# A change to a kernel

A Trainium2 kernel in Tile for eight cores. Each change is traced through the code before it is run; then its result is given, and at the end why.

## The inputs

From the reference program:

~~~python
kernel_name = 'mk_prb_d1_jaxref_r4_78d7f6'
_drawn_inputs = setup_float32
def setup_float32(seed: int=0):
    np.random.seed(seed)
    _w = jnp.asarray
    def _L0_attn_setup():
        import jax, jax.numpy as jnp
        import numpy as np
        D_MODEL = 256
        D_STATE = 16
        D_CONV = 4
        EXPAND = 2
        D_INNER = D_MODEL * EXPAND
        B_SZ = 2
        SEQ = 1024
        key = jax.random.key(0)
        ks = jax.random.split(key, 11)
        rn = lambda i, shape, scale=1.0: jax.random.normal(ks[i], shape, jnp.float32) * scale
        return {'x': rn(0, (B_SZ, SEQ, D_MODEL)), 'W_in': rn(1, (D_MODEL, D_INNER), D_MODEL ** (-0.5)), 'b_in': rn(2, (D_INNER,), 0.01), 'conv_w': rn(3, (D_INNER, 1, D_CONV), 0.1), 'conv_b': rn(4, (D_INNER,), 0.01), 'A': rn(5, (D_STATE, D_STATE), 0.1), 'Bp': rn(6, (D_STATE,)), 'Cp': rn(7, (D_STATE,)), 'Dp': rn(8, (1,)), 'W_out': rn(9, (D_INNER, D_MODEL), D_INNER ** (-0.5)), 'b_out': rn(10, (D_MODEL,), 0.01)}
    _L0_attn_in = _L0_attn_setup()
    def _L0_ffn_setup():
        import jax, jax.numpy as jnp
        import numpy as np
        NUM_HEADS = 16
        TOP_K = 2
        key = jax.random.key(0)
        ks = jax.random.split(key, 5)
        B, S, D, E = (4, 512, 256, 8)
        scale = 0.02
        return {'x': jax.random.normal(ks[0], (B, S, D), dtype=jnp.float32), 'W_qkv': jax.random.normal(ks[1], (D, 3 * D), dtype=jnp.float32) * scale, 'b_qkv': jnp.zeros((3 * D,), dtype=jnp.float32), 'W_gate': jax.random.normal(ks[2], (D, E), dtype=jnp.float32) * scale, 'b_gate': jnp.zeros((E,), dtype=jnp.float32), 'W_experts': jax.random.normal(ks[3], (E, D, D), dtype=jnp.float32) * scale, 'b_experts': jnp.zeros((E, D), dtype=jnp.float32)}
    _L0_ffn_in = _L0_ffn_setup()
    _d = {'L0_attn_x': _L0_attn_in['x'], 'L0_attn_W_in': _L0_attn_in['W_in'], 'L0_attn_b_in': _L0_attn_in['b_in'], 'L0_attn_conv_w': _L0_attn_in['conv_w'], 'L0_attn_conv_b': _L0_attn_in['conv_b'], 'L0_attn_A': _L0_attn_in['A'], 'L0_attn_Bp': _L0_attn_in['Bp'], 'L0_attn_Cp': _L0_attn_in['Cp'], 'L0_attn_Dp': _L0_attn_in['Dp'], 'L0_attn_W_out': _L0_attn_in['W_out'], 'L0_attn_b_out': _L0_attn_in['b_out'], 'L0_ffn_W_qkv': _L0_ffn_in['W_qkv'], 'L0_ffn_b_qkv': _L0_ffn_in['b_qkv'], 'L0_ffn_W_gate': _L0_ffn_in['W_gate'], 'L0_ffn_b_gate': _L0_ffn_in['b_gate'], 'L0_ffn_W_experts': _L0_ffn_in['W_experts'], 'L0_ffn_b_experts': _L0_ffn_in['b_experts']}
    _x0 = _d['L0_attn_x']
    _d['L0_attn_x'] = jax.random.normal(jax.random.fold_in(jax.random.key(0), 1), (8, 512, 256), dtype=_x0.dtype)
    del _x0
    return _d
def setup_float32(seed=0):
    import zlib
    import numpy as np
    out = dict(_drawn_inputs(seed))
    spreads = {'L0_ffn_b_qkv': (0.0, 0.1),
     'L0_ffn_b_gate': (0.0, 0.273),
     'L0_ffn_b_experts': (0.0, 0.361)}
    factors = {'L0_attn_b_in': 8.0, 'L0_attn_b_out': 6.082, 'L0_ffn_W_qkv': 4.433}
    for name, (base, spread) in spreads.items():
        noise = np.random.default_rng([zlib.crc32(name.encode()), seed]).standard_normal(out[name].shape)
        drawn = base * np.exp(spread * noise) if base else spread * noise
        out[name] = jnp.asarray(drawn.astype(out[name].dtype))
    for name, factor in factors.items():
        out[name] = (out[name] * factor).astype(out[name].dtype)
    return out
def setup_inputs():
    return {k: jnp.asarray(v).astype(jnp.bfloat16) for k, v in setup_float32(0).items()}
~~~

## The kernel

This version passes the check below. Lines that stand in the diff are not repeated here, as marked.

~~~python
import concourse.bass as bass
import concourse.tile as tile
from concourse import mybir
from concourse.libnrt import PhysicalAddress, get_dma_mask_from_physical, logical_to_physical_core_id
BF = mybir.dt.bfloat16
F32 = mybir.dt.float32
ALU = mybir.AluOpType
AF = mybir.ActivationFunctionType
AX = mybir.AxisListType
ENG = mybir.EngineType
ALL = ("core_a", "core_b", "hbm")
def input_shard_spec():
    return {"L0_attn_x": (ALL, None, None)}
def kernel(tc: tile.TileContext, ins: dict, outs: list) -> None:
    nc = tc.nc
# ... lines 16 to 26 stand in the diff
    ts = bass.ts
    with tc.collective(replica_groups=[list(range(8))], shared_outs=[e[:] for e in every], sems=4) as cc:
        for arm in tc.SwitchCoreId([ENG.Pool, ENG.SP], n=128):
            rank = arm.logical % 8
            base = arm.logical - rank
            dst = PhysicalAddress.from_phys(logical_to_physical_core_id(base))
            if rank == 0:
                cc.wait_entry_barrier(synchronizes=[e[:] for e in every])
                total = 0
                for r in range(1, 8):
                    m = get_dma_mask_from_physical(logical_to_physical_core_id(base + r), dst.phys)
                    total += bin(m).count("1")
                for s in range(4):
                    nc.sync.dma_start(out=out[0, ts(s, 128), :], in_=o_sb[s][:])
                    cc.wait_inc(cc.sems[s], total, acquire=[every[s][:]])
                    nc.sync.dma_start(out=out[1:8, ts(s, 128), :].rearrange("r p d -> p r d"), in_=every[s][:])
            else:
                mask = get_dma_mask_from_physical(int(arm) % 128, dst.phys)
# ... lines 45 to 50 stand in the diff
    kp = nc.dram_tensor("kp_scratch", [1, 640], BF)
    cd = nc.dram_tensor("c_scratch", [32, 128], BF)
    x = ins["L0_attn_x"]
    x_sb = cp.tile([128, 4, 256], BF, name="x_sb")
    xv = x[0, :, :].rearrange("(s p) d -> p s d", p=128)
    nc.sync.dma_start(out=x_sb[:, 0:2, :], in_=xv[:, 0:2, :])
    nc.scalar.dma_start(out=x_sb[:, 2:4, :], in_=xv[:, 2:4, :])
    a_bf = cp.tile([16, 32], BF, name="a_bf")
    A = ins["L0_attn_A"]
    nc.scalar.dma_start(out=a_bf[:, 0:16], in_=A[:, :])
    nc.scalar.dma_start(out=a_bf[:, 16:32], in_=A[:, :].rearrange("i j -> j i"))
    wqkv = cp.tile([128, 2, 768], BF, name="wqkv")
    wv = ins["L0_ffn_W_qkv"][:, :].rearrange("(c p) n -> p c n", p=128)
    nc.sync.dma_start(out=wqkv[:, :, 0:512], in_=wv[:, :, 0:512])
    bq_bf = cp.tile([128, 6], BF, name="bq_bf")
    nc.sync.dma_start(out=bq_bf[:], in_=ins["L0_ffn_b_qkv"][:].rearrange("(c p) -> p c", p=128))
    bc_bf = cp.tile([16, 2], BF, name="bc_bf")
    nc.sync.dma_start(out=bc_bf[:, 0:1], in_=ins["L0_attn_Bp"][:].unsqueeze(1))
    nc.sync.dma_start(out=bc_bf[:, 1:2], in_=ins["L0_attn_Cp"][:].unsqueeze(1))
    nc.sync.dma_start(out=wqkv[:, :, 512:768], in_=wv[:, :, 512:768])
    wones = cp.tile([128, 512], BF, name="wones")
    V.memset(wones[:], 1.0)
    ones = wones[:, 0:128]
    dum = cp.tile([128, 1], F32, name="dum")
    V.memset(dum[:], 0.0)
    zk = cp.tile([1, 128], BF, name="zk")
    V.memset(zk[:], 0.0)
    eps = cp.tile([128, 1], F32, name="eps")
    V.memset(eps[:], 1e-5)
    S.activation(out=dum[:], in_=dum[:], func=AF.Sqrt)
    ident = cp.tile([128, 128], BF, name="ident")
    P.affine_select(out=ident[:], in_=ones, pattern=[[-1, 128]], base=0, channel_multiplier=1,
                    compare_op=ALU.is_equal, fill=0.0)
    wg = cp.tile([128, 2, 8], BF, name="wg")
    P.dma_start(out=wg[:], in_=ins["L0_ffn_W_gate"][:, :].rearrange("(c p) n -> p c n", p=128))
    bg = cp.tile([128, 8], BF, name="bg")
    P.dma_start(out=bg[:], in_=ins["L0_ffn_b_gate"][:].unsqueeze(0).broadcast_to([128, 8]))
    ones_f = cp.tile([128, 4, 2], F32, name="ones_f")
    P.memset(ones_f[:], 1.0)
    blk = cp.tile([128, 4, 2], F32, name="blk")
    P.affine_select(out=blk[:], in_=ones_f[:], pattern=[[-32, 4], [-16, 2]], base=0, channel_multiplier=1,
                    compare_op=ALU.is_ge, fill=0.0)
    P.affine_select(out=blk[:], in_=blk[:], pattern=[[32, 4], [16, 2]], base=15, channel_multiplier=-1,
                    compare_op=ALU.is_ge, fill=0.0)
    vext = cp.tile([128, 4, 16, 17], BF, name="vext")
    P.memset(vext[:, :, :, 16:17], 1.0)
    S0 = cp.tile([16, 32], F32, name="S0")
    X = cp.tile([16, 16], F32, name="Xall")
    Y = cp.tile([16, 32], F32, name="Yall")
    P.tensor_copy(out=X[:, 0:1], in_=bc_bf[:, 0:1])
    P.tensor_copy(out=Y[:, 0:1], in_=bc_bf[:, 1:2])
    nc.sync.dma_start(out=kp[0:1, 0:128], in_=zk[:])
    d_bf = cp.tile([1, 1], BF, name="d_bf")
    nc.sync.dma_start(out=d_bf[:], in_=ins["L0_attn_Dp"][:].unsqueeze(1))
    cw_bf = cp.tile([128, 4, 4], BF, name="cw_bf")
    nc.sync.dma_start(out=cw_bf[:], in_=ins["L0_attn_conv_w"][:, 0, :].rearrange("(c p) j -> p c j", p=128))
    cb_bf = cp.tile([128, 4, 2], BF, name="cb_bf")
    nc.sync.dma_start(out=cb_bf[:, :, 0], in_=ins["L0_attn_conv_b"][:].rearrange("(c p) -> p c", p=128))
    nc.sync.dma_start(out=cb_bf[:, :, 1], in_=ins["L0_attn_b_in"][:].rearrange("(c p) -> p c", p=128))
    win = cp.tile([128, 2, 512], BF, name="win")
    nc.sync.dma_start(out=win[:], in_=ins["L0_attn_W_in"][:, :].rearrange("(c p) n -> p c n", p=128))
    wex = cp.tile([128, 8, 2, 256], BF, name="wex")
    for e2 in range(2):
# ... lines 114 to 144 stand in the diff
    rstd = cp.tile([128, 4], F32, name="rstd")
    xn = cp.tile([128, 4, 256], BF, name="xn")
    xnT = cp.tile([128, 2, 512], BF, name="xnT")
    for h in range(2):
        for s in (2 * h, 2 * h + 1):
            V.bn_stats(out=st6[:, s, :], in_=x_sb[:, s, :])
        for s in (2 * h, 2 * h + 1):
            V.bn_aggr(out=mv[:, s, :], in_=st6[:, s, :])
        S.activation(out=rstd[:, ts(h, 2)], in_=mv[:, ts(h, 2), 1], func=AF.Sqrt, bias=eps[:])
    S.activation(out=dum[:], in_=dum[:], func=AF.Exp)
    S.activation(out=S0[:], in_=a_bf[:], func=AF.Tanh)
    for h in range(2):
        V.reciprocal(out=rstd[:, ts(h, 2)], in_=rstd[:, ts(h, 2)])
        for s in (2 * h, 2 * h + 1):
            V.tensor_scalar(out=xn[:, s, :], in0=x_sb[:, s, :], scalar1=mv[:, s, 0:1], scalar2=rstd[:, s:s + 1],
                            op0=ALU.subtract, op1=ALU.mult)
    for h in range(2):
        tp = scp.tile([128, 2, 2, 128], BF, name="tp", tag="sc")
        for si in range(2):
            for c in range(2):
                T.transpose(out=tp[:, c, si, :], in_=xn[:, h * 2 + si, ts(c, 128)], identity=ident[:])
        dummy(2 - h)
        V.tensor_copy(out=xnT[:, :, ts(h, 256)], in_=tp[:].rearrange("p c s t -> p c (s t)"))
    mk = cp.tile([128, 2], F32, name="mk")
    bq = cp.tile([128, 6], F32, name="bq")
    V.tensor_reduce(out=mk[:], in_=blk[:].rearrange("p g e -> p e g"), axis=AX.X, op=ALU.add)
    V.tensor_copy(out=bq[:], in_=bq_bf[:])
# ... lines 172 to 220 stand in the diff
    gm = cp.tile([128, 4, 8], F32, name="gm")
    gi = cp.tile([128, 4, 8], mybir.dt.uint32, name="gi")
    gf = cp.tile([128, 4, 2], F32, name="gf")
    ge = cp.tile([128, 4, 8], F32, name="ge")
    sel = cp.tile([128, 4, 2, 8], F32, name="sel")
    gs = cp.tile([128, 4], F32, name="gs")
    cmb = cp.tile([128, 8, 4], BF, name="cmb")
    io_i = cp.tile([128, 8], mybir.dt.int32, name="io_i")
# ... lines 229 to 266 stand in the diff
    P.memset(upad[:, :, 0:8], 0.0)
    P.memset(brow[:], 0.0)
    P.memset(cT[:], 0.0)
    P.memset(cT[0:32, :], 1.0)
    jrev = cp.tile([128, 128], BF, name="jrev")
    P.affine_select(out=jrev[:], in_=ones, pattern=[[1, 128]], base=-127, channel_multiplier=1,
                    compare_op=ALU.is_equal, fill=0.0)
    nc.sync.dma_start(out=brow[0:8, :], in_=ins["L0_ffn_b_experts"][:, :])
    nc.sync.dma_start(out=brow[8:9, :], in_=ins["L0_attn_b_out"][:].unsqueeze(0))
    nc.sync.dma_start(out=brow[9:10, :], in_=ins["L0_ffn_b_qkv"][512:768].unsqueeze(0))
    cw = cp.tile([128, 4, 4], F32, name="cw")
# ... lines 278 to 424 stand in the diff
~~~

## The check

Each version is built for the chip and then run in the instruction-level simulator with its race detector on. The run must end, and the outputs must be finite and agree with the reference within bounds. A version can fail by a data race, a semaphore race, a deadlock, NaN or inf, wrong values, a read of memory that it has not written, or a refusal by the build. The simulator fills memory that was never written with NaN and refuses most reads of bytes that still belong to an earlier tile. Tile gives a tile its slot at its first write; tiles of one tag take their slots in the order in which the code first writes them, while other ready work may be reordered; a deadlock over slots is found when the kernel is built.

## Change 1, to the kernel above

~~~diff
--- before.py
+++ after.py
@@ -16,11 +16,11 @@
     with (
         tc.sbuf_pool(name="const", bufs=1) as cp,
         tc.sbuf_pool(name="work", bufs=2) as wp,
-        tc.sbuf_pool(name="pt", bufs=14) as ptp,
+        tc.sbuf_pool(name="pt", bufs=64) as ptp,
         tc.psum_pool(name="sc", bufs=5) as scp,
         tc.psum_pool(name="mm", bufs=1) as mmp,
     ):
-        if True:
+        with tc.manual_schedule(engines={ENG.PE, ENG.Activation, ENG.DVE, ENG.Pool, ENG.SP}):
             o_sb, every = _body(tc, nc, ins, cp, wp, ptp, scp, mmp)
             _gather(tc, nc, outs[0], o_sb, every)
 def _gather(tc, nc, out, o_sb, every):
@@ -45,6 +45,50 @@
                 for s in range(4):
                     cc.remote_dma(every[s][:, rank - 1, :], o_sb[s][:], remote_sem=cc.sems[s],
                                   pid=dst.pnc, routing_id=dst.rid, dma_engine_mask=mask)
+POOL_CONV = (0,)
+class _Stage:
+    def __init__(self, name, engs, fn, deps, alloc, free, prio, bonus, lag):
+        self.name, self.engs, self.fn, self.deps = name, engs, fn, deps
+        self.alloc, self.free, self.prio, self.bonus, self.lag = alloc, free, prio, bonus, lag
+    def run(self):
+        self.fn(self.eng, self.bank)
+def _order(stages, clock, banks):
+    clock, banks = dict(clock), dict(banks)
+    lat = 0.12
+    done, order, todo = {}, [], list(stages)
+    holder = {h: b for b, h in banks.items() if isinstance(h, str)}
+    while todo:
+        best = None
+        for t in todo:
+            if any(d not in done for d in t.deps):
+                continue
+            bank, ready = None, 0.0
+            if t.alloc:
+                free = [(at, b) for b, at in banks.items() if not isinstance(at, str)]
+                if not free:
+                    continue
+                ready, bank = min(free)
+            for eng, cost in t.engs.items():
+                at = max([clock[eng], ready] + [done[d][0] + (lat if done[d][1] != eng else 0.06) for d in t.deps])
+                key = (at - t.bonus + (cost if len(t.engs) > 1 else 0.0) * 0.5, t.prio)
+                if at <= clock[eng] + t.bonus:
+                    key = (clock[eng], t.prio)
+                if best is None or key < best[0]:
+                    best = (key, t, eng, cost, at, bank)
+        _, t, eng, cost, at, bank = best
+        t.eng, t.bank = eng, bank
+        end = at + cost
+        clock[eng] = end
+        done[t.name] = (end + t.lag, eng)
+        if t.alloc:
+            holder[t.alloc] = bank
+            banks[bank] = t.alloc
+        if t.free:
+            banks[holder.pop(t.free)] = end + lat
+        t.at = at
+        order.append(t)
+        todo.remove(t)
+    return order
 def _body(tc, nc, ins, cp, wp, ptp, scp, mmp):
     ts = bass.ts
     V, P, S, T = nc.vector, nc.gpsimd, nc.scalar, nc.tensor
@@ -114,31 +158,12 @@
         nc.sync.dma_start(out=wex[:, ts(e2, 4), :, :],
                           in_=ins["L0_ffn_W_experts"][ts(e2, 4), :, :].rearrange("e (c p) n -> p e c n", p=128))
     wout = cp.tile([128, 4, 256], BF, name="wout")
-    def general(shape, dt=F32, tag="gen"):
-        return mmp.tile(shape, dt, name=tag, tag=tag)
-    warm = general([128, 512], tag="acc")
+    def general(shape, dt=F32, bank=0):
+        return mmp.tile(shape, dt, name=f"b{bank}", tag=f"b{bank}")
+    warm = general([128, 512], bank=2)
     def dummy(n):
         for _ in range(n):
             T.matmul(warm[:, 0:256], lhsT=ones, rhs=wones[:, 0:256], start=True, stop=True)
-    st = {"S": S0}
-    def chain(step, tag="acc"):
-        small = general([16, 64], tag=tag)
-        sc_ = st["S"]
-        PW, PT = sc_[:, 0:16], sc_[:, 16:32]
-        if step < 8:
-            T.matmul(small[:, 0:16], lhsT=PT, rhs=PW, start=True, stop=True)
-            T.matmul(small[:, 16:32], lhsT=PW, rhs=PT, start=True, stop=True)
-        n = 2 ** step if step < 4 else 2 ** (step - 4)
-        if step < 4:
-            T.matmul(small[:, 32:32 + n], lhsT=PT, rhs=X[:, 0:n], start=True, stop=True)
-        else:
-            T.matmul(small[:, 32:32 + n], lhsT=PW, rhs=Y[:, 0:n], start=True, stop=True)
-        if step < 8:
-            s2 = cp.tile([16, 32], F32, name=f"S{step + 1}")
-            V.tensor_copy(out=s2[:], in_=small[:, 0:32])
-            st["S"] = s2
-        dst = X if step < 4 else Y
-        V.tensor_copy(out=dst[:, n:2 * n], in_=small[:, 32:32 + n])
     dummy(18)
     st6 = cp.tile([128, 4, 6], F32, name="st6")
     mv = cp.tile([128, 4, 2], F32, name="mv")
@@ -172,49 +197,82 @@
     qT = [cp.tile([128, 512], BF, name=f"qT{m}") for m in range(2)]
     kT = [[cp.tile([128, 512], BF, name=f"kT{m}{e}") for e in range(2)] for m in range(2)]
     qk_ps = {}
-    def qk_mm(m):
-        ps = qk_ps[m] = (general([128, 512], tag="gen"), general([128, 512], tag="moe"))
+    def qk_mm(m, w, bank):
+        ps = qk_ps[m, w] = general([128, 512], bank=bank)
         for h in range(2):
-            for w in (1, 0):
-                for c in range(2):
-                    T.matmul(ps[w][:, ts(h, 256)], lhsT=wqkv[:, c, w * 256 + m * 128:w * 256 + (m + 1) * 128],
-                             rhs=xnT[:, c, ts(h, 256)], start=(c == 0), stop=(c == 1))
+            for c in range(2):
+                T.matmul(ps[:, ts(h, 256)], lhsT=wqkv[:, c, w * 256 + m * 128:w * 256 + (m + 1) * 128],
+                         rhs=xnT[:, c, ts(h, 256)], start=(c == 0), stop=(c == 1))
+    def bias_evac(eng, out, ps, bias):
+        if eng == "ACT":
+            S.activation(out=out, in_=ps, func=AF.Identity, bias=bias)
+        else:
+            V.tensor_scalar(out=out, in0=ps, scalar1=bias, scalar2=None, op0=ALU.add)
+    def q_evac(m, eng):
+        bias_evac(eng, qT[m][:], qk_ps[m, 0][:], bq[:, m:m + 1])
     def k_evac(m, e):
-        V.tensor_scalar(out=kT[m][e][:], in0=qk_ps[m][1][:], scalar1=bq[:, 2 + m:3 + m],
+        V.tensor_scalar(out=kT[m][e][:], in0=qk_ps[m, 1][:], scalar1=bq[:, 2 + m:3 + m],
                         scalar2=mk[:, e:e + 1], op0=ALU.add, op1=ALU.mult)
+    st = {"S": S0}
+    stages = []
+    def add(name, eng, cost, fn, deps=(), alloc=None, free=None, prio=50, bonus=0.0, lag=0.0):
+        stages.append(_Stage(name, eng if isinstance(eng, dict) else {eng: cost}, fn, tuple(deps), alloc, free, prio,
+                             bonus, lag))
     t_att = cp.tile([128, 4, 256], F32, name="t_att")
-    pts = {}
-    def batch(k):
+    pts, units, accs = {}, {}, {}
+    def scores(k):
         s, m, e = k // 4, (k // 2) % 2, k % 2
-        units = [scp.tile([128, 4, 128], F32, name="s_ps", tag="sc") for _ in range(4)]
+        for r in range(4):
+            units[k, r] = scp.tile([128, 4, 128], F32, name="s_ps", tag="sc")
         for kt in range(4):
             for r in range(4):
-                T.matmul(units[r][:, kt, :], lhsT=kT[m][e][32 * r:32 * r + 32, ts(kt, 128)],
+                T.matmul(units[k, r][:, kt, :], lhsT=kT[m][e][32 * r:32 * r + 32, ts(kt, 128)],
                          rhs=qT[m][32 * r:32 * r + 32, ts(s, 128)], start=True, stop=True)
+    def exps(k, r):
+        pt = pts[k, r] = ptp.tile([128, 4, 128], BF, name="pt")
+        S.activation(out=pt[:], in_=units.pop((k, r))[:], func=AF.Exp, scale=0.25)
+    def pv(i, e, bank):
+        m = i % 2
+        if e == 0:
+            accs[i] = general([128, 8, 17], bank=bank)
+        acc = accs[i]
         for r in range(4):
-            pt = ptp.tile([128, 4, 128], BF, name="pt")
-            S.activation(out=pt[:], in_=units[r][:], func=AF.Exp, scale=0.25)
-            pts[4 * k + r] = pt
-    def pv(i):
+            pt = pts.pop((2 * i + e, r))
+            hl = 2 * r + e
+            for kt in range(4):
+                T.matmul(acc[:, hl, :], lhsT=pt[:, kt, :], rhs=vext[:, kt, m * 8 + hl, :],
+                         start=(kt == 0), stop=(kt == 3))
+    def norm(i):
         s, m = i // 2, i % 2
-        acc = general([128, 8, 17], tag="acc")
-        for e in range(2):
-            for r in range(4):
-                pt = pts.pop(8 * i + 4 * e + r)
-                hl = 2 * r + e
-                for kt in range(4):
-                    T.matmul(acc[:, hl, :], lhsT=pt[:, kt, :], rhs=vext[:, kt, m * 8 + hl, :],
-                             start=(kt == 0), stop=(kt == 3))
+        acc = accs.pop(i)
         rc = wp.tile([128, 8], F32, name="rc")
         V.reciprocal(out=rc[:], in_=acc[:, :, 16])
         V.tensor_tensor(out=t_att[:, s, ts(m, 128)].rearrange("p (h d) -> p h d", d=16),
                         in0=acc[:, :, 0:16], in1=rc[:].unsqueeze(2).to_broadcast([128, 8, 16]), op=ALU.mult)
-    tasks = []
-    def task(cost, slot=0):
-        def deco(f):
-            tasks.append((cost, slot, f))
-            return f
-        return deco
+    add("k01", "DVE", 0.72, lambda e, b: k_evac(0, 1), free="k0", prio=5)
+    add("q1mm", "PE", 0.55, lambda e, b: qk_mm(1, 0, b), alloc="q1", prio=10)
+    add("k1mm", "PE", 0.55, lambda e, b: qk_mm(1, 1, b), alloc="k1", prio=10)
+    add("q1", {"ACT": 0.57, "DVE": 0.66}, 0, lambda e, b: q_evac(1, e), ["q1mm"], free="q1", prio=10)
+    add("k10", "DVE", 0.72, lambda e, b: k_evac(1, 0), ["k1mm"], prio=10)
+    add("k11", "DVE", 0.72, lambda e, b: k_evac(1, 1), ["k1mm", "k10"], free="k1", prio=20)
+    for k in range(16):
+        kk = ("", "k01", "k10", "k11")[k % 4]
+        deps = [kk] if kk else []
+        if (k // 2) % 2:
+            deps.append("q1")
+        if k:
+            deps.append(f"E{k - 1}.2")
+        if k == 0:
+            deps.append("start")
+        add(f"S{k}", "PE", 0.48, lambda e, b, k=k: scores(k), deps, prio=0, bonus=0.3)
+        for r in range(4):
+            add(f"E{k}.{r}", "ACT", 0.478, lambda e, b, k=k, r=r: exps(k, r), [f"S{k}"], prio=2, bonus=0.1)
+    for i in range(8):
+        for e_ in range(2):
+            deps = ["V0", "V1", f"E{2 * i + e_}.3"] + ([f"P{i}.0"] if e_ else [])
+            add(f"P{i}.{e_}", "PE", 0.43, lambda e, b, i=i, e_=e_: pv(i, e_, b), deps,
+                alloc=None if e_ else f"acc{i}", prio=31 if i < 7 else 3)
+        add(f"N{i}", "DVE", 0.35, lambda e, b, i=i: norm(i), [f"P{i}.1"], free=f"acc{i}", prio=8)
     cbc = cp.tile([128, 8, 512], BF, name="cbc")
     xc = [[cp.tile([128, 2, 256], BF, name=f"xc{h}{e}") for e in range(8)] for h in range(2)]
     g = cp.tile([128, 4, 8], F32, name="g")
@@ -229,38 +287,49 @@
     io_f = cp.tile([128, 8], F32, name="io_f")
     P.iota(io_i[:], pattern=[[1, 8]], base=0, channel_multiplier=0)
     P.tensor_copy(out=io_f[:], in_=io_i[:])
-    qk_mm(0)
-    S.activation(out=qT[0][:], in_=qk_ps[0][0][:], func=AF.Identity, bias=bq[:, 0:1])
-    k_evac(0, 0)
-    chain(0)
-    batch(0)
-    k_evac(0, 1)
-    lg = general([128, 4, 8])
-    for s in range(4):
-        for c in range(2):
-            T.matmul(lg[:, s, :], lhsT=xnT[:, c, ts(s, 128)], rhs=wg[:, c, :], start=(c == 0), stop=(c == 1))
-    V.tensor_tensor(out=g[:], in0=lg[:], in1=bg[:].unsqueeze(1).to_broadcast([128, 4, 8]), op=ALU.add)
-    chain(1)
-    for s in range(4):
-        V.max(out=gm[:, s, :], in_=g[:, s, :])
-    V.tensor_tensor(out=ge[:], in0=g[:], in1=gm[:, :, 0:1].to_broadcast([128, 4, 8]), op=ALU.subtract)
-    S.activation(out=ge[:], in_=ge[:], func=AF.Exp)
-    qk_mm(1)
-    chain(2)
-    S.activation(out=qT[1][:], in_=qk_ps[1][0][:], func=AF.Identity, bias=bq[:, 1:2])
-    k_evac(1, 0)
-    batch(1)
-    chain(3)
-    for s in range(4):
-        V.max_index(out=gi[:, s, :], in_max=gm[:, s, :], in_values=g[:, s, :])
-    V.tensor_copy(out=gf[:], in_=gi[:, :, 0:2])
-    V.tensor_tensor(out=sel[:], in0=gf[:].unsqueeze(3).to_broadcast([128, 4, 2, 8]),
-                    in1=io_f[:].unsqueeze(1).unsqueeze(1).to_broadcast([128, 4, 2, 8]), op=ALU.is_equal)
-    V.tensor_reduce(out=gs[:], in_=ge[:], axis=AX.X, op=ALU.add)
-    V.reciprocal(out=gs[:], in_=gs[:])
-    V.tensor_tensor(out=ge[:], in0=ge[:], in1=gs[:].unsqueeze(2).to_broadcast([128, 4, 8]), op=ALU.mult)
-    V.tensor_tensor(out=sel[:, :, 0, :], in0=sel[:, :, 0, :], in1=sel[:, :, 1, :], op=ALU.add)
-    V.tensor_tensor(out=cmb[:].rearrange("p e s -> p s e"), in0=ge[:], in1=sel[:, :, 0, :], op=ALU.mult)
+    def gate_mm(b):
+        lg = st["lg"] = general([128, 4, 8], bank=b)
+        for s in range(4):
+            for c in range(2):
+                T.matmul(lg[:, s, :], lhsT=xnT[:, c, ts(s, 128)], rhs=wg[:, c, :], start=(c == 0), stop=(c == 1))
+    def gate_max():
+        V.tensor_tensor(out=g[:], in0=st["lg"][:], in1=bg[:].unsqueeze(1).to_broadcast([128, 4, 8]), op=ALU.add)
+        for s in range(4):
+            V.max(out=gm[:, s, :], in_=g[:, s, :])
+        V.tensor_tensor(out=ge[:], in0=g[:], in1=gm[:, :, 0:1].to_broadcast([128, 4, 8]), op=ALU.subtract)
+    def gate_top2():
+        for s in range(4):
+            V.max_index(out=gi[:, s, :], in_max=gm[:, s, :], in_values=g[:, s, :])
+        V.tensor_copy(out=gf[:], in_=gi[:, :, 0:2])
+        V.tensor_tensor(out=sel[:], in0=gf[:].unsqueeze(3).to_broadcast([128, 4, 2, 8]),
+                        in1=io_f[:].unsqueeze(1).unsqueeze(1).to_broadcast([128, 4, 2, 8]), op=ALU.is_equal)
+        V.tensor_tensor(out=sel[:, :, 0, :], in0=sel[:, :, 0, :], in1=sel[:, :, 1, :], op=ALU.add)
+    def gate_comb():
+        V.tensor_reduce(out=gs[:], in_=ge[:], axis=AX.X, op=ALU.add)
+        V.reciprocal(out=gs[:], in_=gs[:])
+        V.tensor_tensor(out=ge[:], in0=ge[:], in1=gs[:].unsqueeze(2).to_broadcast([128, 4, 8]), op=ALU.mult)
+        V.tensor_tensor(out=cmb[:].rearrange("p e s -> p s e"), in0=ge[:], in1=sel[:, :, 0, :], op=ALU.mult)
+    def c_tr(b):
+        cps = st["cps"] = general([32, 128], BF, bank=b)
+        T.transpose(out=cps[:], in_=cmb[:].rearrange("p e s -> p (e s)"), identity=ident[:])
+    def c_out():
+        csb = cp.tile([32, 128], BF, name="csb")
+        V.tensor_copy(out=csb[:], in_=st["cps"][:])
+        nc.sync.dma_start(out=cd[:, :], in_=csb[:])
+        for h in range(2):
+            nc.sync.dma_start(out=cbc[:, :, ts(h, 256)],
+                              in_=cd[:, :].rearrange("(e h s) t -> e h (s t)", e=8, h=2)[:, h, :].unsqueeze(0)
+                              .broadcast_to([128, 8, 256]))
+        nc.sync.dma_start(out=cT[0:8, :], in_=cd[:, :].rearrange("(e s) t -> e (s t)", e=8))
+        nc.sync.dma_start(out=wout[:], in_=ins["L0_attn_W_out"][:, :].rearrange("(c p) n -> p c n", p=128))
+    add("lg", "PE", 0.35, lambda e, b: gate_mm(b), alloc="lg", prio=6)
+    add("gmax", "DVE", 0.75, lambda e, b: gate_max(), ["lg"], free="lg", prio=7)
+    add("gexp", "ACT", 0.12, lambda e, b: S.activation(out=ge[:], in_=ge[:], func=AF.Exp), ["gmax"], prio=1)
+    add("gtop", "DVE", 0.75, lambda e, b: gate_top2(), ["gmax"], prio=6)
+    add("gcmb", "DVE", 0.6, lambda e, b: gate_comb(), ["gtop", "gexp"], prio=6)
+    add("ctr", "PE", 0.15, lambda e, b: c_tr(b), ["gcmb"], alloc="cps", prio=4)
+    add("cout", "DVE", 0.15, lambda e, b: c_out(), ["ctr"], free="cps", prio=4, lag=5.9)
+    add("cbc1", "SP", 0.1, lambda e, b: None, ["cout"], lag=1.7)
     brow = cp.tile([128, 256], BF, name="brow")
     cT = cp.tile([128, 512], BF, name="cT")
     upad = cp.tile([128, 4, 520], BF, name="upad")
@@ -278,147 +347,169 @@
     cb = cp.tile([128, 4, 2], F32, name="cb")
     V.tensor_copy(out=cb[:], in_=cb_bf[:])
     V.tensor_copy(out=cw[:], in_=cw_bf[:])
-    def c_task():
-        cps = general([32, 128], BF)
-        T.transpose(out=cps[:], in_=cmb[:].rearrange("p e s -> p (e s)"), identity=ident[:])
-        csb = cp.tile([32, 128], BF, name="csb")
-        V.tensor_copy(out=csb[:], in_=cps[:])
-        nc.sync.dma_start(out=cd[:, :], in_=csb[:])
-        nc.sync.dma_start(out=cbc[:].rearrange("p e t -> p (e t)"),
-                          in_=cd[:, :].rearrange("r t -> (r t)").unsqueeze(0).broadcast_to([128, 4096]))
-        nc.sync.dma_start(out=cT[0:8, :], in_=cd[:, :].rearrange("(e s) t -> e (s t)", e=8))
-        nc.sync.dma_start(out=wout[:], in_=ins["L0_attn_W_out"][:, :].rearrange("(c p) n -> p c n", p=128))
-    def v_task(s2):
-        ps = general([128, 2, 256], tag="moe")
+    def v_mm(s2, b):
+        ps = st["v", s2] = general([128, 2, 256], bank=b)
         for si in range(2):
             for c in range(2):
                 T.matmul(ps[:, si, :], lhsT=xnT[:, c, ts(s2 * 2 + si, 128)], rhs=wqkv[:, c, 512:768],
                          start=(c == 0), stop=(c == 1))
-        V.tensor_copy(out=vext[:, 2 * s2:2 * s2 + 2, :, 0:16], in_=ps[:].rearrange("p s (h d) -> p s h d", d=16))
+    def copy(eng, out, in_):
+        if eng == "ACT":
+            S.copy(out=out, in_=in_)
+        else:
+            V.tensor_copy(out=out, in_=in_)
+    def v_evac(s2, eng):
+        copy(eng, vext[:, 2 * s2:2 * s2 + 2, :, 0:16], st["v", s2][:].rearrange("p s (h d) -> p s h d", d=16))
+    for s2 in range(2):
+        add(f"Vmm{s2}", "PE", 0.53, lambda e, b, s2=s2: v_mm(s2, b), alloc=f"V{s2}", prio=11)
+        add(f"V{s2}", {"DVE": 0.6, "ACT": 0.55}, 0, lambda e, b, s2=s2: v_evac(s2, e), [f"Vmm{s2}"], free=f"V{s2}", prio=11)
+    def chain_mm(step, b):
+        ps = st["ch"] = general([16, 64], bank=b)
+        PW, PT = st["S"][:, 0:16], st["S"][:, 16:32]
+        if step < 8:
+            T.matmul(ps[:, 0:16], lhsT=PT, rhs=PW, start=True, stop=True)
+            T.matmul(ps[:, 16:32], lhsT=PW, rhs=PT, start=True, stop=True)
+        n = 2 ** (step % 4) if step < 8 else 16
+        if step < 4:
+            T.matmul(ps[:, 32:32 + n], lhsT=PT, rhs=X[:, 0:n], start=True, stop=True)
+        else:
+            T.matmul(ps[:, 32:32 + n], lhsT=PW, rhs=Y[:, 0:n], start=True, stop=True)
+    def chain_cp(step):
+        ps = st["ch"]
+        n = 2 ** (step % 4) if step < 8 else 16
+        if step < 8:
+            s2 = st["S"] = cp.tile([16, 32], F32, name=f"S{step + 1}")
+            V.tensor_copy(out=s2[:], in_=ps[:, 0:32])
+        dst = X if step < 4 else Y
+        V.tensor_copy(out=dst[:, n:2 * n], in_=ps[:, 32:32 + n])
+    def k_mm(b):
+        st["kps"] = general([32, 16], bank=b)
+        T.matmul(st["kps"][:], lhsT=Y[:], rhs=X[:], start=True, stop=True)
+    def k_out():
+        kf = cp.tile([32, 16], F32, name="kf")
+        V.tensor_copy(out=kf[:], in_=st["kps"][:])
+        V.tensor_tensor(out=kf[0:1, 0:1], in0=kf[0:1, 0:1], in1=d_bf[:], op=ALU.add)
+        kb = cp.tile([32, 16], BF, name="kb")
+        V.tensor_scalar(out=kb[:], in0=kf[:], scalar1=0.5, scalar2=None, op0=ALU.mult)
+        nc.scalar.dma_start(out=kp[0:1, 128:640].rearrange("a (j i) -> (a j) i", i=16), in_=kb[:])
+        hk = st["hk"] = cp.tile([128, 512], BF, name="hk")
+        src = kp[0:1, 0:512]
+        nc.sync.dma_start(out=hk[:], in_=bass.AP(tensor=src.tensor, offset=1, ap=[[1, 128], [1, 512]]))
+    for i in range(9):
+        add(f"cm{i}", "PE", 0.16, lambda e, b, i=i: chain_mm(i, b), [f"cc{i - 1}"] if i else ["start"], alloc=f"ch{i}",
+            prio=1, lag=0.1)
+        add(f"cc{i}", "DVE", 0.17, lambda e, b, i=i: chain_cp(i), [f"cm{i}"], free=f"ch{i}", prio=1)
+    add("km", "PE", 0.1, lambda e, b: k_mm(b), ["cc8"], alloc="km", prio=1, lag=0.1)
+    add("ko", "DVE", 0.35, lambda e, b: k_out(), ["km"], free="km", prio=1, lag=5.2)
+    G = cp.tile([128, 512], BF, name="G")
+    def g_mm(b):
+        st["g"] = general([128, 512], bank=b)
+        T.matmul(st["g"][:], lhsT=jrev[:], rhs=st["hk"][:], start=True, stop=True)
+    add("gm", "PE", 0.27, lambda e, b: g_mm(b), ["ko"], alloc="gm", prio=35)
+    add("G", {"DVE": 0.6, "ACT": 0.5}, 0, lambda e, b: copy(e, G[:], st["g"][:]), ["gm"], free="gm", prio=12)
     yc = {}
     vc = [cp.tile([128, 512], BF, name=f"vc{c}") for c in range(4)]
     vn = cp.tile([128, 4, 512], BF, name="vn")
-    def u_task(c):
-        ps = general([128, 512])
+    yT = [cp.tile([128, 512], BF, name=f"yT{c}") for c in range(4)]
+    def u_mm(c, b):
+        ps = st["u", c] = general([128, 512], bank=b)
         for k in range(2):
             T.matmul(ps[:], lhsT=win[:, k, ts(c, 128)], rhs=xnT[:, k, :], start=(k == 0), stop=(k == 1))
-        if c < 2:
-            S.activation(out=upad[:, c, 8:520], in_=ps[:], func=AF.Identity, bias=cb[:, c, 1:2])
+    def conv_v(c, j):
+        if j == 0:
+            yc[c] = cp.tile([128, 512], F32, name=f"yconv{c}")
+            V.tensor_scalar(out=yc[c][:], in0=upad[:, c, 5:517], scalar1=cw[:, c, 0:1], scalar2=cb[:, c, 0:1],
+                            op0=ALU.mult, op1=ALU.add)
         else:
-            V.tensor_scalar(out=upad[:, c, 8:520], in0=ps[:], scalar1=cb[:, c, 1:2], scalar2=None, op0=ALU.add)
-    def conv(c, eng, steps):
-        if 0 in steps:
-            yc[c] = wp.tile([128, 512], F32, name="yconv" if eng is V else "yconvp")
-        y = yc[c]
-        if 0 in steps:
-            eng.tensor_scalar(out=y[:], in0=upad[:, c, 5:517], scalar1=cw[:, c, 0:1], scalar2=cb[:, c, 0:1],
-                              op0=ALU.mult, op1=ALU.add)
-        for j in range(1, 4):
-            if j not in steps:
-                continue
-            if eng is P:
-                t = wp.tile([128, 512], F32, name="tconv")
-                P.tensor_scalar(out=t[:], in0=upad[:, c, 5 + j:517 + j], scalar1=cw[:, c, j:j + 1], scalar2=1.0,
-                                op0=ALU.mult, op1=ALU.mult)
-                P.tensor_tensor(out=y[:] if j < 3 else vc[c][:], in0=t[:], in1=y[:], op=ALU.add)
-                continue
-            eng.scalar_tensor_tensor(out=y[:] if j < 3 else vc[c][:], in0=upad[:, c, 5 + j:517 + j],
-                                   scalar=cw[:, c, j:j + 1], in1=y[:], op0=ALU.mult, op1=ALU.add)
-    def tr_task(c):
-        ps = general([128, 4, 128], BF)
+            V.scalar_tensor_tensor(out=yc[c][:] if j < 3 else vc[c][:], in0=upad[:, c, 5 + j:517 + j],
+                                   scalar=cw[:, c, j:j + 1], in1=yc[c][:], op0=ALU.mult, op1=ALU.add)
+    def conv_p(c, j):
+        if j == 0:
+            yc[c] = cp.tile([128, 512], F32, name=f"yconv{c}")
+            P.tensor_scalar(out=yc[c][:], in0=upad[:, c, 5:517], scalar1=cw[:, c, 0:1], scalar2=cb[:, c, 0:1],
+                            op0=ALU.mult, op1=ALU.add)
+        else:
+            t = wp.tile([128, 512], F32, name="tconv")
+            P.tensor_scalar(out=t[:], in0=upad[:, c, 5 + j:517 + j], scalar1=cw[:, c, j:j + 1], scalar2=1.0,
+                            op0=ALU.mult, op1=ALU.mult)
+            P.tensor_tensor(out=yc[c][:] if j < 3 else vc[c][:], in0=t[:], in1=yc[c][:], op=ALU.add)
+    def tr_mm(c, b):
+        ps = st["t", c] = general([128, 4, 128], BF, bank=b)
         for a in range(4):
             T.transpose(out=ps[:, a, :], in_=vc[c][:, ts(a, 128)], identity=ident[:])
-        V.tensor_copy(out=vn[:, :, ts(c, 128)], in_=ps[:])
-    G = cp.tile([128, 512], BF, name="G")
-    def kfin():
-        small = general([32, 16], tag="moe")
-        T.matmul(small[:], lhsT=Y[:], rhs=X[:], start=True, stop=True)
-        kf = cp.tile([32, 16], F32, name="kf")
-        V.tensor_copy(out=kf[:], in_=small[:])
-        V.tensor_tensor(out=kf[0:1, 0:1], in0=kf[0:1, 0:1], in1=d_bf[:], op=ALU.add)
-        kb = cp.tile([32, 16], BF, name="kb")
-        V.tensor_scalar(out=kb[:], in0=kf[:], scalar1=0.5, scalar2=None, op0=ALU.mult)
-        nc.sync.dma_start(out=kp[0:1, 128:640].rearrange("a (j i) -> (a j) i", i=16), in_=kb[:])
-        hk = cp.tile([128, 512], BF, name="hk")
-        src = kp[0:1, 0:512]
-        nc.sync.dma_start(out=hk[:], in_=bass.AP(tensor=src.tensor, offset=1, ap=[[1, 128], [1, 512]]))
-        st["hk"] = hk
-    def g_task():
-        gps = general([128, 512])
-        T.matmul(gps[:], lhsT=jrev[:], rhs=st["hk"][:], start=True, stop=True)
-        V.tensor_copy(out=G[:], in_=gps[:])
-    yT = [cp.tile([128, 512], BF, name=f"yT{c}") for c in range(4)]
-    def z_task(c):
-        ps = general([128, 512])
+    def z_mm(c, b):
+        ps = st["z", c] = general([128, 512], bank=b)
         for a in range(4):
             T.matmul(ps[:, 128 * a:512], lhsT=vn[:, a, ts(c, 128)], rhs=G[:, 0:512 - 128 * a],
                      start=(a == 0), stop=(a == 3), skip_group_check=True)
-        th = wp.tile([128, 512], F32, name="th")
-        S.activation(out=th[:], in_=ps[:], func=AF.Tanh)
-        V.scalar_tensor_tensor(out=yT[c][:], in0=th[:], scalar=1.0, in1=ps[:], op0=ALU.add, op1=ALU.mult)
+    def z_tanh(c):
+        th = st["th", c] = wp.tile([128, 512], F32, name="th")
+        S.activation(out=th[:], in_=st["z", c][:], func=AF.Tanh)
+    for c in range(4):
+        pool = c in POOL_CONV
+        add(f"um{c}", "PE", 0.53, lambda e, b, c=c: u_mm(c, b), alloc=f"u{c}", prio=16 + c)
+        add(f"u{c}", {"ACT": 0.62, "DVE": 0.66}, 0,
+            lambda e, b, c=c: bias_evac(e, upad[:, c, 8:520], st["u", c][:], cb[:, c, 1:2]), [f"um{c}"],
+            free=f"u{c}", prio=16 + c)
+        for j in range(4):
+            deps = [f"u{c}"] if j == 0 else [f"cv{c}.{j - 1}"]
+            if pool:
+                add(f"cv{c}.{j}", "POOL", 0.75 if j == 0 else 2.0, lambda e, b, c=c, j=j: conv_p(c, j), deps, prio=10 + c)
+            else:
+                add(f"cv{c}.{j}", "DVE", 0.46 if j == 0 else 0.67, lambda e, b, c=c, j=j: conv_v(c, j), deps, prio=20 + c)
+        add(f"tm{c}", "PE", 0.28, lambda e, b, c=c: tr_mm(c, b), [f"cv{c}.3"], alloc=f"t{c}", prio=32)
+        add(f"t{c}", "DVE", 0.33, lambda e, b, c=c: V.tensor_copy(out=vn[:, :, ts(c, 128)], in_=st["t", c][:]),
+            [f"tm{c}"], free=f"t{c}", prio=9)
+        add(f"zm{c}", "PE", 0.66, lambda e, b, c=c: z_mm(c, b), [f"t{c}", "G"], alloc=f"z{c}", prio=34)
+        add(f"th{c}", "ACT", 0.478, lambda e, b, c=c: z_tanh(c), [f"zm{c}"], prio=1)
+        add(f"y{c}", "DVE", 0.6, lambda e, b, c=c: V.scalar_tensor_tensor(
+            out=yT[c][:], in0=st["th", c][:], scalar=1.0, in1=st["z", c][:], op0=ALU.add, op1=ALU.mult), [f"th{c}"],
+            free=f"z{c}", prio=9)
     base = [cp.tile([128, 256], F32, name=f"base{s}") for s in range(4)]
+    o_sb = [cp.tile([128, 256], BF, name=f"o_sb{s}") for s in range(4)]
+    every = [cp.tile([128, 7, 256], BF, name=f"every{s}") for s in range(4)]
     def moe_mul(h, e, eng):
-        eng.tensor_tensor(out=xc[h][e][:], in0=xnT[:, :, ts(h, 256)],
-                          in1=cbc[:, e, ts(h, 256)].unsqueeze(1).to_broadcast([128, 2, 256]), op=ALU.mult)
-    mo = {}
-    def moe_mm(s, part, last):
-        if part == 0:
-            mo[s] = general([128, 256], tag="moe")
-        half = mo[s][:]
+        (V if eng == "DVE" else P).tensor_tensor(
+            out=xc[h][e][:], in0=xnT[:, :, ts(h, 256)],
+            in1=cbc[:, e, ts(h, 256)].unsqueeze(1).to_broadcast([128, 2, 256]), op=ALU.mult)
+    def moe_mm(s, part, b):
         h, si = s // 2, s % 2
         if part == 0:
-            T.matmul(half, lhsT=cT[:, ts(s, 128)], rhs=brow[:], start=True, stop=False, skip_group_check=True)
+            st["m", s] = general([128, 256], bank=b)
+        ps = st["m", s]
         for e in range(4 * part, 4 * part + 4):
             for c in range(2):
-                T.matmul(half, lhsT=xc[h][e][:, c, ts(si, 128)], rhs=wex[:, e, c, :], start=False,
-                         stop=(last and e == 7 and c == 1), skip_group_check=True)
-        if last and part == 1:
-            V.tensor_tensor(out=base[s][:], in0=half, in1=x_sb[:, s, :], op=ALU.add)
-    def wout_mm(s, accumulate):
-        half = (mo[s] if accumulate else general([128, 256], tag="moe"))[:]
+                T.matmul(ps[:], lhsT=xc[h][e][:, c, ts(si, 128)], rhs=wex[:, e, c, :],
+                         start=(e == 0 and c == 0), stop=False)
+        if part == 1:
+            T.matmul(ps[:], lhsT=cT[:, ts(s, 128)], rhs=brow[:], start=False, stop=True)
+    def wout_mm(s, b):
+        ps = st["w", s] = general([128, 256], bank=b)
         for c in range(4):
-            T.matmul(half, lhsT=yT[c][:, ts(s, 128)], rhs=wout[:, c, :], start=(c == 0 and not accumulate),
-                     stop=(c == 3), skip_group_check=True)
-        V.tensor_tensor(out=base[s][:], in0=half, in1=x_sb[:, s, :] if accumulate else base[s][:], op=ALU.add)
-    o_sb = [cp.tile([128, 256], BF, name=f"o_sb{s}") for s in range(4)]
-    every = [cp.tile([128, 7, 256], BF, name=f"every{s}") for s in range(4)]
-    def final(s):
-        V.tensor_tensor(out=o_sb[s][:], in0=t_att[:, s, :], in1=base[s][:], op=ALU.add)
-    def muls(h, es, eng):
-        for e in es:
-            moe_mul(h, e, eng)
-    def seq(slot, *fs):
-        for f in fs:
-            task(0, slot)(f)
-    seq(1, lambda: chain(4), c_task, lambda: u_task(0), lambda: conv(0, P, range(4)), lambda: k_evac(1, 1),
-        lambda: chain(5))
-    seq(2, lambda: u_task(1), lambda: v_task(0), lambda: chain(6), lambda: conv(1, P, range(4)), lambda: v_task(1),
-        lambda: chain(7))
-    seq(3, lambda: u_task(2), lambda: chain(8, "moe"))
-    seq(4, kfin, lambda: u_task(3), lambda: conv(2, V, range(4)))
-    seq(5, lambda: conv(3, V, range(4)))
-    seq(6, lambda: tr_task(2), lambda: muls(0, range(8), V), g_task)
-    seq(7, lambda: moe_mm(0, 0, True), lambda: tr_task(3), lambda: tr_task(0))
-    seq(8, lambda: z_task(2), lambda: moe_mm(0, 1, True))
-    seq(9, lambda: muls(1, range(0, 8), P), lambda: tr_task(1), lambda: moe_mm(1, 0, True), lambda: z_task(3))
-    seq(10, lambda: z_task(0), lambda: moe_mm(1, 1, True))
-    seq(11, lambda: z_task(1), lambda: moe_mm(2, 0, False))
-    seq(12, lambda: moe_mm(2, 1, False), lambda: wout_mm(2, True), lambda: wout_mm(0, False))
-    seq(13, lambda: wout_mm(1, False), lambda: (final(0), final(1)), lambda: moe_mm(3, 0, False))
-    seq(14, lambda: moe_mm(3, 1, False), lambda: wout_mm(3, True))
-    run = 0
-    done_pv = 0
-    tasks.sort(key=lambda t: t[1])
-    for k in range(1, 16):
-        if k > 1:
-            batch(k)
-        if k >= 3 and k % 2 == 1:
-            pv(done_pv)
-            done_pv += 1
-        while run < len(tasks) and tasks[run][1] <= k:
-            tasks[run][2]()
-            run += 1
-    final(2)
-    pv(done_pv)
-    final(3)
+            T.matmul(ps[:], lhsT=yT[c][:, ts(s, 128)], rhs=wout[:, c, :], start=(c == 0), stop=(c == 3))
+    def accum(s, key, first):
+        V.tensor_tensor(out=base[s][:], in0=st[key, s][:], in1=x_sb[:, s, :] if first else base[s][:], op=ALU.add)
+    for h in range(2):
+        for e_ in range(8):
+            add(f"x{h}.{e_}", {"DVE": 0.335} if h == 0 else {"POOL": 1.107}, 0, lambda e, b, h=h, e_=e_: moe_mul(h, e_, e),
+                ["cbc1" if h else "cout"], prio=19 if h == 0 else 25)
+    for s in range(4):
+        h = s // 2
+        add(f"M{s}.0", "PE", 1.05, lambda e, b, s=s: moe_mm(s, 0, b), [f"x{h}.{i}" for i in range(4)], alloc=f"m{s}",
+            prio=60 + s)
+        add(f"M{s}.1", "PE", 1.18, lambda e, b, s=s: moe_mm(s, 1, b), [f"M{s}.0"] + [f"x{h}.{i}" for i in range(4, 8)],
+            prio=33)
+        add(f"B{s}", "DVE", 0.335, lambda e, b, s=s: accum(s, "m", True), [f"M{s}.1"], free=f"m{s}", prio=9)
+        add(f"W{s}", "PE", 0.53, lambda e, b, s=s: wout_mm(s, b), [f"B{s}"] + [f"y{c}" for c in range(4)], alloc=f"w{s}", prio=50)
+        add(f"A{s}", "DVE", 0.335, lambda e, b, s=s: accum(s, "w", False), [f"W{s}", f"B{s}"], free=f"w{s}", prio=9)
+        add(f"F{s}", "DVE", 0.335, lambda e, b, s=s: V.tensor_tensor(
+            out=o_sb[s][:], in0=t_att[:, s, :], in1=base[s][:], op=ALU.add), [f"A{s}", f"N{2 * s}", f"N{2 * s + 1}"], prio=14)
+    qk_mm(0, 1, 1)
+    qk_mm(0, 0, 0)
+    q_evac(0, "ACT")
+    k_evac(0, 0)
+    add("start", "PE", 0.0, lambda e, b: None, prio=0, lag=0.1)
+    for t in _order(stages, {"PE": 7.5, "ACT": 8.0, "DVE": 8.15, "POOL": 9.0, "SP": 9.0}, {0: 8.0, 1: "k0", 2: 7.0}):
+        t.run()
+        print(f'{t.at:7.2f} {t.eng:5s} {t.name:8s} {t.prio} bank={t.bank if t.alloc else None}')
     return o_sb, every
~~~

### Trace

1. The hunks, in order.
- Pool `pt` goes from 14 to 64 slots, and `if True:` becomes `with tc.manual_schedule(engines=...)`.
- `_Stage` and `_order` are new: a Python list scheduler that fixes emission order and picks a bank of 0, 1 or 2 per accumulator.
- `general` uses tags `b0`, `b1`, `b2`; `warm` sits in `b2`.
- q/k, scores, exp, pv and norm become stages.
- The gate is split into stages, and `cbc` is loaded in two halves.
- v, chain, kfin, conv, transpose, z, moe and wout become stages. The `kb` store moves to `nc.scalar`, and `yconv{c}` moves to `cp`.
- Tail: three qk/q/k calls, the `start` stage, then `_order(...)` and `t.run()`.

2. PSUM count. `sc` has 5 slots of [128,4,128] F32, 2048 B each, so 5 banks. `mm` now has three tags with `bufs=1`, so 3 banks. The total is 8, the number the Trainium skill's PSUM page gives per partition. The space fits exactly.

3. SBUF. One pt tile is 4*128*2 = 1024 B, so the pool takes 64 KiB. Large const tiles: `every` 14 KiB, `xc` 16 KiB, `wex` 8, `cbc` 8, `yconv` 8, and qT, kT, vc, vn, yT, base, t_att, upad and the weights bring const to roughly 113 KiB. `work` is about 8 KiB (`tconv` and `th`, two slots of 2 KiB each). The sum is near 185 KiB against about 208 usable, so the margin exceeds 20 KiB.

4. Can `_order` get stuck with `best` None? Every name in a deps list is added: `start`, `k01`, `q1`, `V0`, `cc8`, `ko`, `G`, `cout`, `cbc1`, `N{i}` among them; `start` is added before `_order` is called. A stage that holds a bank must finish without another allocation. `acc{i}` waits on `P{i}.1`, hence `E{2i+1}.3` and `S{2i+1}`. For i=1, S3 needs k11, which needs k1mm; that is already emitted, since P1.0 needs E2.3, S2 and k10. `m{s}` waits on x stages, which allocate nothing. `z{c}` waits on th and y only. Chain, gate, u, t and w are each freed by one evacuation. Bank 1 starts as `"k0"`, and k01 has no deps and frees it. Some stage is always eligible.

5. Does bank reuse match real last accesses? Bank 0: `qk_mm(0, 0, 0)` is read by `q_evac(0, "ACT")`, emitted before any stage. Bank 1: read by `k_evac(0, 0)` and by k01, which frees it. Bank 2: `warm`'s last writes are the `dummy(2 - h)` calls, emitted earlier. z: tanh reads, then y reads and frees. cps: `c_out` reads and frees. Each new tile under a tag is emitted after the old tile's last reader.

6. Score slots: 5 slots, 4 tiles per batch. S1 depends on `E0.2`. At that point E0.0, E0.1 and E0.2 precede it, so slot 4 plus three released ones serve S1. For k=8, S8 follows E7.2 in the same way; for k=15, S15 follows E14.2. All E stages share one prio and one ACT clock, and ties keep list order, so E{k-1}.3 precedes E{k}.0. No cycle forms. The two `tp` tiles of this tag are consumed before S0.

7. Could `th`, with two slots, close a cycle? th2 needs th0's slot, freed by y0 on DVE. y has prio 9, ahead of conv (20) and x0 (19), so it is taken soon after th0 ends. Should th2 be emitted slightly before y0, y0 itself needs only th0 and z0. A cycle would need a DVE item ahead of y0 that waits on ACT work behind th2, and such an item is emitted after that ACT work, by when y0 is long ready at prio 9. Only N (8), gate and chain items outrank it. A cycle is remote. `tconv` and `rc` are written and consumed inside one stage.

8. Are all reads emitted after their writes? `bq`, `mk`, `io_f`, `cb`, `cw`, `jrev`, `upad`, `brow` and `cT` memsets are all traced before the final loop; stage definitions emit nothing. `st["hk"]` is written in ko, and gm depends on it. `cT[0:8]` and `wout` come from `cout`, an ancestor of every M and hence of every W. vext: both V0 and V1 precede each P, and its ones column comes from `P.memset`. vn: `zm{c}` reads only columns `ts(c, 128)`, written by `t{c}`. Nothing is read early.

9. Chain arithmetic. Steps 0..3 give n = 1, 2, 4, 8 on X; steps 4..7 give 1, 2, 4, 8 on Y; step 8 gives 16, writing Y[:,16:32]. The old formula gave the same values. cm{i} depends on cc{i-1}, so `st["S"]` and `st["ch"]` are current.

10. Accumulation flags. moe: `start` only at e=0, c=0 (part 0), then 7 plus 8 adding matmuls, then cT/brow with stop. The first writes all 256 columns and the bank is held until B{s}, so no other `first_mm` clears its bits, which is the hazard the Trainium skill's PSUM page describes. z: a=0 covers columns 0..511, later a the suffix. pv: each head's four kt matmuls are consecutive, so a later head's start clears bits only of finished heads. wout is now a separate group, added into `base` by A{s}; the sum is the same as before.

11. DRAM. cd rows are e*4+s; `(e h s)` with h=2, s=2 merges to 256 contiguous elements, landing in `cbc[:, :, ts(h, 256)]`, which matches the old layout. kb is stored through ACT and read back through SP. Does queue order matter? The Trainium skill's DMA page says even one queue orders no dependent DMAs, so the former same-queue pair also needed a completion wait; dependencies on `kp` are derived from the accesses. The hk read spans 1..639, covering both stores to kp.

12. Engine legality. POOL gets conv 0 and x1 products, all SBUF. ACT gets Identity, Copy, Exp and Tanh. DVE instructions take one PSUM tensor: y reads th from SBUF and z from PSUM; norm reads acc plus SBUF rc.

13. `_gather` now sits inside the manual order. Its rank-0 SP loop and remote sends follow the F stages that write o_sb, and its semaphores and masks are unchanged. Its effect under manual order is not fully printed, so this remains some uncertainty.

14. Weighing: no step leads to a failure. The riskiest accesses are bank reuse under the fixed order, closed by `banks[holder.pop(t.free)] = end + lat` at the true last reader, and score slots, closed by `deps.append(f"E{k - 1}.2")`. A slot deadlock around `th` is the remaining doubt. The forecast is a pass.

Verdict before the run: it passes the check (chance of passing: 77 in 100).

### Result

The version passed the check.

## Why change 1 passed

A near version deadlocked:

~~~text
concourse.bass_interp.DeadlockException: Deadlock detected!
Tile pt_529 (needed by I-530, InstActivation from kernel.py::233) is waiting for a slot of tag 'pt' (without tag= or offset=, a tile's tag is its name) of pool 'pt' (bufs=14); all of that tag's slots are held by pt_338, pt_349, pt_365, pt_387, pt_395, pt_409, pt_417, pt_424, pt_459, pt_465, pt_481, pt_503, pt_510, pt_520.
Tile s_ps_538 (needed by I-542, InstMatmult from kernel.py::229) is waiting for a slot of tag 'sc' of pool 'sc' (bufs=5); all of that tag's slots are held by s_ps_485, s_ps_486, s_ps_535, s_ps_536, s_ps_537.
[cut]
~~~

From that version to this one (the hunks that bear on the fault; 4 others are left out):

~~~diff
--- before.py
+++ after.py
@@ -17,5 +17,5 @@
         tc.sbuf_pool(name="const", bufs=1) as cp,
         tc.sbuf_pool(name="work", bufs=2) as wp,
-        tc.sbuf_pool(name="pt", bufs=14) as ptp,
+        tc.sbuf_pool(name="pt", bufs=64) as ptp,
         tc.psum_pool(name="sc", bufs=5) as scp,
         tc.psum_pool(name="mm", bufs=1) as mmp,
@@ -272,5 +272,5 @@
             deps = ["V0", "V1", f"E{2 * i + e_}.3"] + ([f"P{i}.0"] if e_ else [])
             add(f"P{i}.{e_}", "PE", 0.43, lambda e, b, i=i, e_=e_: pv(i, e_, b), deps,
-                alloc=None if e_ else f"acc{i}", prio=40 if i < 7 else 3)
+                alloc=None if e_ else f"acc{i}", prio=31 if i < 7 else 3)
         add(f"N{i}", "DVE", 0.35, lambda e, b, i=i: norm(i), [f"P{i}.1"], free=f"acc{i}", prio=8)
     cbc = cp.tile([128, 8, 512], BF, name="cbc")
@@ -350,10 +354,14 @@
                 T.matmul(ps[:, si, :], lhsT=xnT[:, c, ts(s2 * 2 + si, 128)], rhs=wqkv[:, c, 512:768],
                          start=(c == 0), stop=(c == 1))
-    def v_evac(s2):
-        V.tensor_copy(out=vext[:, 2 * s2:2 * s2 + 2, :, 0:16],
-                      in_=st["v", s2][:].rearrange("p s (h d) -> p s h d", d=16))
+    def copy(eng, out, in_):
+        if eng == "ACT":
+            S.copy(out=out, in_=in_)
+        else:
+            V.tensor_copy(out=out, in_=in_)
+    def v_evac(s2, eng):
+        copy(eng, vext[:, 2 * s2:2 * s2 + 2, :, 0:16], st["v", s2][:].rearrange("p s (h d) -> p s h d", d=16))
     for s2 in range(2):
-        add(f"Vmm{s2}", "PE", 0.53, lambda e, b, s2=s2: v_mm(s2, b), alloc=f"V{s2}", prio=30)
-        add(f"V{s2}", "DVE", 0.6, lambda e, b, s2=s2: v_evac(s2), [f"Vmm{s2}"], free=f"V{s2}", prio=30)
+        add(f"Vmm{s2}", "PE", 0.53, lambda e, b, s2=s2: v_mm(s2, b), alloc=f"V{s2}", prio=11)
+        add(f"V{s2}", {"DVE": 0.6, "ACT": 0.55}, 0, lambda e, b, s2=s2: v_evac(s2, e), [f"Vmm{s2}"], free=f"V{s2}", prio=11)
     def chain_mm(step, b):
         ps = st["ch"] = general([16, 64], bank=b)
~~~

The easiest place to break was the `pt` tag. `exps` writes a new `pt` tile for each pair of k and r: 16 × 4 = 64 tiles. Only `pv` reads them, on the tensor engine, after `V0` and `V1`. The passing version has `bufs=64`, so no `pt` tile ever waits for another's release. The rule from the code's language is that tiles of one tag share the pool's `bufs` slots. That a slot deadlock is found at build is stated with the check.

The near version had `bufs=14`. Its message says that pt_529, needed by I-530, waits while 14 `pt` tiles hold every slot, and that s_ps_538, needed by I-542, waits while five `s_ps` tiles hold all `sc` slots. A ring is likely: I-530 is an exp needing a `pt` slot; the score tiles stay held until their exps run; the matmul I-542 waits on the tensor queue, with the `pv` that would release `pt` tiles behind it. The cut message does not name that `pv`.

The near version also ranked `P{i}.{e_}` for i < 7 at prio 40 and `Vmm{s2}`/`V{s2}` at 30, against 31 and 11 here, which tends to put `pv` late. Whether either change alone would clear the ring is not run. `_order` models banks but no `pt` slots, so 64 slots close the `pt` wait whatever order it picks.

On a chip. No chip run of this version is shown, and a pass in the simulator leaves that open.

The trace in hindsight. The forecast was right, but no step examined `pt` slot reuse. Step 3 only measured its space: 64 × 1024 B = 64 KiB, which is correct. The missing reason is 16 × 4 = 64 tiles for 64 slots.

Step 7 is false in "Only N (8), gate and chain items outrank it": `k01` is also a DVE stage, with prio 5, against 9 for `y{c}`.

Step 1 miscounts in "three qk/q/k calls": the tail makes four, `qk_mm` twice, then `q_evac` and `k_evac`. Nothing later in the trace rests on that count.

Step 6 shows that five slots serve the score batches when exps proceed. It does not test an exp held for a `pt` slot, which is what the near message shows.

Step 13 rested partly on unprinted behaviour of the manual order. The pass settles that doubt and the `th` doubt of step 7 for the simulator.

To carry over. When a change fixes the emission order by a scheduler that tracks PSUM banks but not SBUF slots, count the tiles each untracked tag can hold before its reader is emitted, and compare that with `bufs`.
